# A change to a kernel

A Trainium2 kernel in raw Bass. Each change is traced through the code before it is run; then its result is given, and at the end why.

## The inputs

From the reference program:

~~~python
kernel_name = 'mk_rec_standalone_d1_rec_r8_e2b2ad'
_drawn_inputs = setup_inputs
def setup_inputs(seed: int=0):
    np.random.seed(seed)
    _w = jnp.asarray
    def _rec_inputs():
        import jax
        import jax.numpy as jnp
        _rk = jax.random.key(seed)
        r_query = -0.00154741 + 1.00114 * jax.random.normal(jax.random.fold_in(_rk, 1), (1024, 128), jnp.float32)
        r_keys = -0.00010897 + 0.999902 * jax.random.normal(jax.random.fold_in(_rk, 2), (1024, 200, 128), jnp.float32)
        r_mask = jax.random.randint(jax.random.fold_in(_rk, 3), (1024, 200), 0, 2, jnp.int32)
        return (r_query, r_keys, r_mask)
    r_query, r_keys, r_mask = _rec_inputs()
    def _L0_rec_setup():
        import jax, jax.numpy as jnp
        import numpy as np
        B, N, D = (256, 200, 128)
        H1, H2 = (256, 128)
        key = jax.random.key(seed)
        ks = jax.random.split(key, 6)
        query = jax.random.normal(ks[0], (B, D), dtype=jnp.float32)
        keys = jax.random.normal(ks[1], (B, N, D), dtype=jnp.float32)
        mask = jax.random.randint(ks[2], (B, N), 0, 2, dtype=jnp.int32)
        W1 = jax.random.normal(ks[3], (4 * D, H1), dtype=jnp.float32) / np.sqrt(4 * D)
        b1 = jnp.zeros((H1,), dtype=jnp.float32)
        W2 = jax.random.normal(ks[4], (H1, H2), dtype=jnp.float32) / np.sqrt(H1)
        b2 = jnp.zeros((H2,), dtype=jnp.float32)
        W3 = jax.random.normal(ks[5], (H2, 1), dtype=jnp.float32) / np.sqrt(H2)
        b3 = jnp.zeros((1,), dtype=jnp.float32)
        return {'query': query, 'keys': keys, 'mask': mask, 'W1': W1, 'b1': b1, 'W2': W2, 'b2': b2, 'W3': W3, 'b3': b3}
    _L0_rec_all = _L0_rec_setup()
    _L0_rec_in = {k: v for k, v in _L0_rec_all.items() if k in ('W1', 'b1', 'W2', 'b2', 'W3', 'b3')}
    del _L0_rec_all
    return {'r_query': r_query, 'r_keys': r_keys, 'r_mask': r_mask, 'L0_rec_W1': _L0_rec_in['W1'], 'L0_rec_b1': _L0_rec_in['b1'], 'L0_rec_W2': _L0_rec_in['W2'], 'L0_rec_b2': _L0_rec_in['b2'], 'L0_rec_W3': _L0_rec_in['W3'], 'L0_rec_b3': _L0_rec_in['b3']}
def setup_inputs(seed=0):
    import zlib
    import numpy as np
    out = dict(_drawn_inputs(seed))
    spreads = {'L0_rec_b1': (0.0, 0.1), 'L0_rec_b2': (0.0, 0.1)}
    factors = {}
    for name, (base, spread) in spreads.items():
        noise = np.random.default_rng([zlib.crc32(name.encode()), seed]).standard_normal(out[name].shape)
        drawn = base * np.exp(spread * noise) if base else spread * noise
        out[name] = jnp.asarray(drawn.astype(out[name].dtype))
    for name, factor in factors.items():
        out[name] = (out[name] * factor).astype(out[name].dtype)
    return out
~~~

## The kernel

This version passes the check below. Lines that stand in the diff are not repeated here, as marked.

~~~python
from contextlib import ExitStack
import concourse.bass as bass
from concourse import mybir
F32 = mybir.dt.float32
F32R = mybir.dt.float32r
I32 = mybir.dt.int32
ALU = mybir.AluOpType
ACT = mybir.ActivationFunctionType
AX_X = mybir.AxisListType.X
P = 128
MASKED_SCORE = -10000.0
LEAST_DENOMINATOR = 1e-12
PAIRS = 16
# ... lines 14 to 41 stand in the diff
    W = 2 * N_KEYS
    N_PAIRS = n_users // 2
    N_GROUPS = N_PAIRS // PAIRS
    GROUP_USERS = 2 * PAIRS
    N_ROUNDS = N_PAIRS // ROUND
# ... lines 47 to 53 stand in the diff
        def psum(name, shape):
            return ctx.enter_context(nc.psum_tensor(name, shape, F32))
        def sem(name):
# ... lines 57 to 92 stand in the diff
        kept_scores = sb("kept_scores", [P, W])
        masked_scores = sb("masked_scores", [P, 2, N_KEYS])
        exps = sb("exps", [P, 2, N_KEYS])
        kept_exps = sb("kept_exps", [P, 2, N_KEYS])
        top = sb("top", [P, 2])
        minus_top = sb("minus_top", [P, 2])
        exp_sum = sb("exp_sum", [P, 2])
# ... lines 100 to 124 stand in the diff
        hidden1_done = sem("hidden1_done")
        high1_done = sem("high1_done")
# ... lines 127 to 133 stand in the diff
        keep_done = sem("keep_done")
        fill_done = sem("fill_done")
        scores_read = sem("scores_read")
# ... lines 137 to 143 stand in the diff
            if not isinstance(value, int) or value > 0:
                eng.wait_ge(semaphore, value)
        def rounds(eng, body, lag_in_tail):
            body(0, ROUND, lambda t, lag: t >= lag)
            with eng.Fori(1, N_ROUNDS) as r:
                body(r, ROUND, lambda t, lag: True)
            if lag_in_tail:
                body(N_ROUNDS, lag_in_tail, lambda t, lag: t < lag)
        def starts_group(t, lag):
# ... lines 153 to 166 stand in the diff
                             keys_t[bass.ds(chunk, 1)].rearrange("o p n -> (o p) n")).then_inc(keys_loaded[c], 16)
# ... lines 168 to 191 stand in the diff
                    before = group - GROUPS_PER_ROUND
                    sp.wait_ge(hidden1_done, (before + 1) * PAIRS)
                    sp.wait_ge(weights_ready, (before + 1) * PAIRS)
                    load_users(group, g)
                    sp.wait_ge(keep_done, before + 1)
                    load_mask(group, g)
                    for n in range(CHUNKS_PER_GROUP):
                        c = g * CHUNKS_PER_GROUP + n
                        sp.wait_ge(pooled_done, before * PAIRS + (n + 1) * CHUNK)
                        load_keys(r * CHUNKS_PER_ROUND + c, c)
                    store(before, g)
            for g in range(GROUPS_PER_ROUND):
                group = N_GROUPS - GROUPS_PER_ROUND + g
                sp.wait_ge(pooled_done, (group + 1) * PAIRS)
                store(group, g)
            for g in range(GROUPS_PER_ROUND):
                sp.wait_ge(out_stored[g], 16 * N_ROUNDS)
# ... lines 209 to 223 stand in the diff
                    if active(t, LAG_SPLIT1):
                        low1(first + (t - LAG_SPLIT1), t)
            def low1(pair, t):
                b = (t - LAG_SPLIT1) % HIDDEN1_BUFS
                pool.wait_ge(high1_done, pair + 1)
                wait(pool, layer2_done, pair - HIDDEN1_BUFS + 1)
                nc.gpsimd.tensor_tensor(hidden1_low[:, b], hidden1[:, b], hidden1_high[:, b].bitcast(F32),
                                        ALU.subtract).then_inc(low1_done, 1)
# ... lines 232 to 252 stand in the diff
                    for s in range(2):
                        user = 2 * at + s
# ... lines 255 to 385 stand in the diff
                if at == 0:
                    wait(dve, out_stored[g], (r + (0 if t >= LAG_POOL else -1)) * 16)
                dve.wait_ge(spread_done, pair + 1)
                wait(dve, pooled_done, pair - 1)
                for s in range(2):
                    user = 2 * at + s
                    last = nc.vector.scalar_tensor_tensor(
                        out=product[:, at % 2, s], in0=keys[:, in_round, s * N_KEYS:(s + 1) * N_KEYS], scalar=1.0,
                        in1=spread_ps[:, s * N_KEYS:(s + 1) * N_KEYS], op0=ALU.mult, op1=ALU.mult,
                        accum_out=pooled[:, g, user:user + 1])
                last.then_inc(pooled_done, 1)
# ... lines 397 to 404 stand in the diff
                    if active(t, LAG_POOL):
                        pool_keys(first + (t - LAG_POOL), t, r)
                    if active(t, LAG_SPLIT1):
                        high1(first + (t - LAG_SPLIT1), t)
                    if active(t, 0):
# ... lines 410 to 427 stand in the diff
                if in_round % CHUNK == 0:
# ... lines 429 to 434 stand in the diff
                                                user_weights[:, b, s, h * P:(h + 1) * P],
                                                keys[:, in_round, s * N_KEYS:(s + 1) * N_KEYS],
# ... lines 437 to 470 stand in the diff
                    if active(t, LAG_LAYER1):
                        layer1(first + (t - LAG_LAYER1), t, r)
                    if active(t, LAG_LAYER2):
# ... lines 474 to 480 stand in the diff
    import numpy as np
    import concourse.bacc as bacc
    from concourse.bass_utils import run_bass_kernel_spmd
    keys = np.asarray(r_keys)
    n_users, n_keys, d = keys.shape
# ... lines 486 to 501 stand in the diff
    nc = bacc.Bacc("TRN2", target_bir_lowering=False, num_devices=1)
    args = [nc.dram_tensor(name, a.shape, mybir.dt.from_np(a.dtype), kind="ExternalInput").ap()
            for name, a in arrays.items()]
    out = nc.dram_tensor("out", (n_users // group_users, d, group_users), F32, kind="ExternalOutput").ap()
    target_attention_kernel(nc, *args, out)
    got = run_bass_kernel_spmd(nc, [arrays], core_ids=[0]).results[0]["out"]
    return np.ascontiguousarray(np.asarray(got).transpose(0, 2, 1)).reshape(n_users, d)
~~~

## The check

Each version is built for the chip and then run in the instruction-level simulator with its race detector on. The run must end, and the outputs must be finite and agree with the reference within bounds. A version can fail by a data race, a semaphore race, a deadlock, NaN or inf, wrong values, a read of memory that it has not written, or a refusal by the build. The simulator fills memory that was never written with NaN and refuses most reads of bytes that still belong to an earlier tile.

## Change 1, to the kernel above

~~~diff
--- before.py
+++ after.py
@@ -14,28 +14,28 @@
 GROUPS_PER_ROUND = 2
 ROUND = PAIRS * GROUPS_PER_ROUND
 CHUNK = 2
-LOW_ROW = 64
+TILE = 32
+TILES = P // TILE
+ROWS = PAIRS // TILES
 LAG_LAYER1 = 2
 LAG_HIDDEN1 = 2
 LAG_SPLIT1 = 3
 LAG_LAYER2 = 5
 LAG_HIDDEN2 = 5
-LAG_HIDDEN2_LOW = 6
-LAG_SCORE = 7
-LAG_TOP = PAIRS + LAG_SCORE
-LAG_EXP = LAG_TOP
-LAG_SUMS = LAG_TOP + 1
-LAG_HIGH_PROBS = LAG_TOP + 2
-LAG_LOW_PROBS = LAG_TOP + 3
-LAG_SPREAD = LAG_TOP + 4
+LAG_SCORE = 6
+LAG_SCORES_READ = PAIRS + LAG_SCORE
+LAG_TOP = LAG_SCORES_READ + 1
+LAG_SUMS = LAG_SCORES_READ + 2
+LAG_PROBS = LAG_SCORES_READ + 3
+LAG_SPREAD = LAG_SCORES_READ + 4
 LAG_POOL = LAG_SPREAD + 1
 WEIGHT_BUFS = 4
 HIDDEN1_BUFS = 4
-HIDDEN2_BUFS = 4
-def target_attention_kernel(nc, keys_t, query_t, mask, w1, b1, w2, b2, w3_column, w3_row, b3, out):
+HIDDEN2_BUFS = 8
+def target_attention_kernel(nc, keys_t, query_t, mask, w1, b1, w2, b2, w3, b3, out):
     n_chunks, _, chunk_columns = keys_t.shape
     n_users = query_t.shape[1]
-    N_KEYS = mask.shape[1] // 2
+    N_KEYS = mask.shape[-1] // 2
     H1 = w1.shape[1]
     H2 = w2.shape[1]
     HALVES = H1 // P
@@ -47,7 +47,9 @@
     CHUNKS_PER_ROUND = ROUND // CHUNK
     CHUNKS_PER_GROUP = PAIRS // CHUNK
     assert H2 == P and chunk_columns == CHUNK * W and n_chunks * CHUNK == N_PAIRS
-    assert N_ROUNDS * ROUND == N_PAIRS and PAIRS <= LOW_ROW
+    assert N_ROUNDS * ROUND == N_PAIRS
+    assert ROUND % HIDDEN1_BUFS == ROUND % HIDDEN2_BUFS == ROUND % WEIGHT_BUFS == PAIRS % TILES == 0
+    assert 2 * ROWS <= TILE
     with ExitStack() as ctx:
         def sb(name, shape, dt=F32):
             return ctx.enter_context(nc.sbuf_tensor(name, shape, dt))
@@ -57,36 +59,27 @@
             return ctx.enter_context(nc.semaphore(name))
         w1_sb = sb("w1_sb", [P, 4, H1])
         bias_weights = sb("bias_weights", [P, H1])
-        key_weights = sb("key_weights", [P, H1])
         w2_sb = sb("w2_sb", [P, HALVES, H2])
-        w2_scaled = sb("w2_scaled", [P, HALVES, H2])
         w2_high = sb("w2_high", [P, HALVES, H2], F32R)
         w2_low = sb("w2_low", [P, HALVES, H2], F32R)
-        w3_bc = sb("w3_bc", [P, H2])
-        w3_bc_negative = sb("w3_bc_negative", [P, H2])
-        w3_bc_size = sb("w3_bc_size", [P, H2])
-        w3_col = sb("w3_col", [P, 1])
-        w3_col_negative = sb("w3_col_negative", [P, 1])
-        w3_col_size = sb("w3_col_size", [P, 1])
-        w3_above = sb("w3_above", [P, 1])
-        w3_below = sb("w3_below", [P, 1])
         b1_sb = sb("b1_sb", [P, HALVES])
         b2_sb = sb("b2_sb", [P, 1])
-        b2_scaled = sb("b2_scaled", [P, 1])
         b3_sb = sb("b3_sb", [P, 1])
-        sign_window = sb("sign_window", [P, PAIRS + P], F32R)
-        selector_f = sb("selector_f", [P, PAIRS, P])
-        selector = sb("selector", [P, PAIRS, P], F32R)
-        per_user = sb("per_user", [P, N_GROUPS, 1 + HALVES, GROUP_USERS])
+        w3_window = sb("w3_window", [P, ROWS + TILE])
+        selector_f = sb("selector_f", [P, ROWS, TILES, P])
+        selector = sb("selector", [P, ROWS, TILES, P], F32R)
+        low_table = sb("low_table", [P, TILES, ROWS])
+        minus_low_row = sb("minus_low_row", [P, 1])
+        all_queries = sb("all_queries", [P, n_users])
+        all_biases = sb("all_biases", [P, N_GROUPS, HALVES, GROUP_USERS])
         keys = sb("keys", [P, ROUND, W])
-        user_cols = sb("user_cols", [P, GROUPS_PER_ROUND, 1 + HALVES, GROUP_USERS])
+        user_queries = sb("user_queries", [P, GROUPS_PER_ROUND, GROUP_USERS])
+        user_biases = sb("user_biases", [P, GROUPS_PER_ROUND, HALVES, GROUP_USERS])
         user_weights = sb("user_weights", [P, WEIGHT_BUFS, 2, H1])
         hidden1 = sb("hidden1", [P, HIDDEN1_BUFS, HALVES, W])
         hidden1_high = sb("hidden1_high", [P, HIDDEN1_BUFS, HALVES, W], F32R)
         hidden1_low = sb("hidden1_low", [P, HIDDEN1_BUFS, HALVES, W], F32R)
         hidden2 = sb("hidden2", [P, HIDDEN2_BUFS, W])
-        hidden2_high = sb("hidden2_high", [P, HIDDEN2_BUFS, W], F32R)
-        hidden2_low = sb("hidden2_low", [P, HIDDEN2_BUFS, W], F32R)
         mask_int = sb("mask_int", [P, GROUPS_PER_ROUND, W], I32)
         keep = sb("keep", [P, GROUPS_PER_ROUND, W])
         fill = sb("fill", [P, GROUPS_PER_ROUND, W])
@@ -100,25 +93,33 @@
         kept_sum = sb("kept_sum", [P, 2])
         denominator = sb("denominator", [P, 2])
         inverse = sb("inverse", [P, 2])
+        values = sb("values", [P, 2, N_KEYS])
+        values_high = sb("values_high", [P, W], F32R)
         probs = sb("probs", [P, GROUPS_PER_ROUND, W], F32R)
         product = sb("product", [P, 2, 2, N_KEYS])
         pooled = sb("pooled", [P, GROUPS_PER_ROUND, GROUP_USERS])
         layer1_ps = psum("layer1_ps", [P, 2, HALVES, 512])
-        layer2_ps = psum("layer2_ps", [P, 2, 512])
+        layer2_ps = psum("layer2_ps", [P, 512])
         score_ps = psum("score_ps", [P, 512])
         spread_ps = psum("spread_ps", [P, 512])
+        key_weights = psum("key_weights", [P, 512])
+        w1_loaded = sem("w1_loaded")
+        queries_all_loaded = sem("queries_all_loaded")
         consts_loaded = sem("consts_loaded")
+        w3_loaded = sem("w3_loaded")
         keys_loaded = [sem(f"keys_loaded{c}") for c in range(CHUNKS_PER_ROUND)]
-        users_loaded = [sem(f"users_loaded{g}") for g in range(GROUPS_PER_ROUND)]
+        queries_loaded = [sem(f"queries_loaded{g}") for g in range(GROUPS_PER_ROUND)]
+        biases_loaded = [sem(f"biases_loaded{g}") for g in range(GROUPS_PER_ROUND)]
         mask_loaded = [sem(f"mask_loaded{g}") for g in range(GROUPS_PER_ROUND)]
         out_stored = [sem(f"out_stored{g}") for g in range(GROUPS_PER_ROUND)]
-        setup_step = sem("setup_step")
+        window_cleared = sem("window_cleared")
         first_weights_ready = sem("first_weights_ready")
         bias_product_done = sem("bias_product_done")
         bias_done = sem("bias_done")
         masks_cleared = sem("masks_cleared")
         selector_step = sem("selector_step")
         selector_ready = sem("selector_ready")
+        w2_high_ready = sem("w2_high_ready")
         consts_ready = sem("consts_ready")
         weights_ready = sem("weights_ready")
         layer1_done = sem("layer1_done")
@@ -127,7 +128,6 @@
         low1_done = sem("low1_done")
         layer2_done = sem("layer2_done")
         hidden2_done = sem("hidden2_done")
-        low2_done = sem("low2_done")
         scores_done = sem("scores_done")
         spread_done = sem("spread_done")
         pooled_done = sem("pooled_done")
@@ -137,7 +137,9 @@
         masked_done = sem("masked_done")
         top_step = sem("top_step")
         exps_done = sem("exps_done")
-        probs_step = sem("probs_step")
+        sums_step = sem("sums_step")
+        values_done = sem("values_done")
+        high_probs_done = sem("high_probs_done")
         probs_done = sem("probs_done")
         block = ctx.enter_context(nc.Block())
         def wait(eng, semaphore, value):
@@ -153,14 +155,24 @@
             return (t - lag) % PAIRS == 0
         def slot(t, lag, n):
             return (t - lag) % n
+        def tile_and_row(at):
+            return at % TILES, at // TILES
+        def scored(r, t, lag, back=0):
+            return r * (ROUND // TILES) + (t - lag - back) // TILES + 1
+        BIAS_PARTS = 2
+        bias_banks = [[layer1_ps[:, 1, h, :] for h in range(HALVES)], [score_ps[:], spread_ps[:]]]
+        part_groups = N_GROUPS // BIAS_PARTS
         @block.sync
         def _(sp):
             def load_users(group, g):
-                sp.dma_start(user_cols[:, g], per_user[:, bass.ds(group, 1)].rearrange("p o a b -> p (o a) b")
-                             ).then_inc(users_loaded[g], 16)
+                sp.dma_start(user_queries[:, g], all_queries[:, bass.ds(group * GROUP_USERS, GROUP_USERS)]
+                             ).then_inc(queries_loaded[g], 16)
+                sp.dma_start(user_biases[:, g], all_biases[:, bass.ds(group, 1)].rearrange("p o a b -> p (o a) b")
+                             ).then_inc(biases_loaded[g], 16)
             def load_mask(group, g):
-                for row in (0, LOW_ROW):
-                    sp.dma_start(mask_int[row:row + PAIRS, g], mask[bass.ds(group * PAIRS, PAIRS), :]
+                for q in range(TILES):
+                    sp.dma_start(mask_int[TILE * q:TILE * q + 2 * ROWS, g],
+                                 mask[bass.ds(group, 1), q].rearrange("o p n -> (o p) n")
                                  ).then_inc(mask_loaded[g], 16)
             def load_keys(chunk, c):
                 sp.dma_start(keys[:, c * CHUNK:(c + 1) * CHUNK].rearrange("p a b -> p (a b)"),
@@ -168,24 +180,16 @@
             def store(group, g):
                 sp.dma_start(out[bass.ds(group, 1)].rearrange("o p n -> (o p) n"), pooled[:, g]
                              ).then_inc(out_stored[g], 16)
-            sp.dma_start(w1_sb[:], w1.rearrange("(a p) h -> p a h", p=P)).then_inc(consts_loaded, 16)
-            sp.dma_start(per_user[:, :, 0, :], query_t.rearrange("p (g u) -> p g u", u=GROUP_USERS)
-                         ).then_inc(consts_loaded, 16)
-            sp.dma_start(b1_sb[:], b1).then_inc(consts_loaded, 16)
-            sp.dma_start(w2_sb[:], w2.rearrange("(a p) h -> p a h", p=P)).then_inc(consts_loaded, 16)
-            sp.dma_start(w3_bc[:], w3_row.to_broadcast([P, H2])).then_inc(consts_loaded, 16)
-            sp.dma_start(w3_col[:], w3_column).then_inc(consts_loaded, 16)
-            sp.dma_start(b2_sb[:], b2).then_inc(consts_loaded, 16)
-            sp.dma_start(b3_sb[:], b3.to_broadcast([P, 1])).then_inc(consts_loaded, 16)
-            load_keys(0, 0)
-            sp.wait_ge(bias_done, 2 * HALVES)
+            sp.dma_start(w1_sb[:], w1.rearrange("(a p) h -> p a h", p=P)).then_inc(w1_loaded, 16)
+            sp.dma_start(all_queries[:], query_t).then_inc(queries_all_loaded, 16)
+            for c in range(CHUNKS_PER_GROUP):
+                load_keys(c, c)
             sp.wait_ge(masks_cleared, 1)
-            for g in range(GROUPS_PER_ROUND):
-                load_users(g, g)
-                load_mask(g, g)
-                for c in range(g * CHUNKS_PER_GROUP, (g + 1) * CHUNKS_PER_GROUP):
-                    if c:
-                        load_keys(c, c)
+            load_mask(0, 0)
+            for c in range(CHUNKS_PER_GROUP, CHUNKS_PER_ROUND):
+                load_keys(c, c)
+            load_mask(1, 1)
+            sp.wait_ge(bias_done, BIAS_PARTS * HALVES)
             with sp.Fori(1, N_ROUNDS) as r:
                 for g in range(GROUPS_PER_ROUND):
                     group = r * GROUPS_PER_ROUND + g
@@ -209,15 +213,17 @@
         @block.gpsimd
         def _(pool):
             nc.gpsimd.memset(mask_int[:], 0).then_inc(masks_cleared, 1)
-            nc.gpsimd.memset(selector_f[:], 0.0).then_inc(selector_step, 1)
+            nc.gpsimd.memset(selector_f[:], 0.0)
+            nc.gpsimd.memset(low_table[:], 0.0).then_inc(selector_step, 1)
             pool.wait_ge(selector_step, 1)
+            rows = [[-1, ROWS], [-TILE, TILES], [0, P]]
+            nc.gpsimd.affine_select(out=low_table[:], in_=low_table[:], compare_op=ALU.not_equal, fill=-1.0,
+                                    base=-ROWS, pattern=[[-TILE, TILES], [-1, ROWS]], channel_multiplier=1)
             nc.gpsimd.affine_select(out=selector_f[:], in_=selector_f[:], compare_op=ALU.not_equal, fill=1.0,
-                                    base=0, pattern=[[-1, PAIRS], [0, P]], channel_multiplier=1
-                                    ).then_inc(selector_step, 1)
+                                    base=0, pattern=rows, channel_multiplier=1).then_inc(selector_step, 1)
             pool.wait_ge(selector_step, 2)
             nc.gpsimd.affine_select(out=selector_f[:], in_=selector_f[:], compare_op=ALU.not_equal, fill=1.0,
-                                    base=-LOW_ROW, pattern=[[-1, PAIRS], [0, P]], channel_multiplier=1
-                                    ).then_inc(selector_ready, 1)
+                                    base=-ROWS, pattern=rows, channel_multiplier=1).then_inc(selector_ready, 1)
             def body(r, steps, active):
                 first = r * ROUND
                 for t in range(steps):
@@ -232,21 +238,30 @@
             rounds(pool, body, LAG_SPLIT1)
         @block.scalar
         def _(act):
-            act.wait_ge(consts_loaded, 16 * 8)
-            for n in range(2):
+            for to, src in ((b1_sb[:], b1), (w2_sb[:], w2.rearrange("(a p) h -> p a h", p=P)), (b2_sb[:], b2),
+                            (b3_sb[:], b3.to_broadcast([P, 1]))):
+                act.dma_start(to, src).then_inc(consts_loaded, 16)
+            act.wait_ge(window_cleared, 1)
+            for column in (ROWS, 2 * ROWS):
+                act.dma_start(w3_window[:, column:column + 1], w3).then_inc(w3_loaded, 16)
+            act.wait_ge(consts_loaded, 16 * 4)
+            for n in range(BIAS_PARTS):
                 for h in range(HALVES):
                     act.wait_ge(bias_product_done, n * HALVES + h + 1)
                     nc.scalar.activation(
-                        per_user[:, n * N_GROUPS // 2:(n + 1) * N_GROUPS // 2, 1 + h, :],
-                        layer1_ps[:, n, h, :].rearrange("p (g u) -> p g u", u=GROUP_USERS),
+                        all_biases[:, n * part_groups:(n + 1) * part_groups, h, :],
+                        bias_banks[n][h].rearrange("p (g u) -> p g u", u=GROUP_USERS),
                         ACT.Identity, bias=b1_sb[:, h:h + 1]).then_inc(bias_done, 1)
-            act.wait_ge(consts_ready, 1)
+            act.wait_ge(bias_done, BIAS_PARTS * HALVES)
             def hidden_layer1(pair, t, r):
                 b, ps = (t - LAG_HIDDEN1) % HIDDEN1_BUFS, slot(t, LAG_HIDDEN1, 2)
                 in_round = (t - LAG_HIDDEN1) % ROUND
                 g, at = in_round // PAIRS, in_round % PAIRS
-                if at == 0:
-                    wait(act, users_loaded[g], (r + (1 if t >= LAG_HIDDEN1 else 0)) * 16)
+                own_round = r if t >= LAG_HIDDEN1 else r - 1
+                in_first = isinstance(own_round, int) and own_round == 0
+                biases = all_biases[:, g] if in_first else user_biases[:, g]
+                if at == 0 and not in_first:
+                    act.wait_ge(biases_loaded[g], own_round * 16)
                 act.wait_ge(layer1_done, pair + 1)
                 wait(act, low1_done, pair - HIDDEN1_BUFS + 1)
                 for h in range(HALVES):
@@ -255,131 +270,117 @@
                         last = nc.scalar.activation(
                             hidden1[:, b, h, s * N_KEYS:(s + 1) * N_KEYS],
                             layer1_ps[:, ps, h, s * N_KEYS:(s + 1) * N_KEYS],
-                            ACT.Relu, bias=user_cols[:, g, 1 + h, user:user + 1])
+                            ACT.Relu, bias=biases[:, h, user:user + 1])
                 last.then_inc(hidden1_done, 1)
-            def hidden_layer2(pair, t):
-                b, ps = (t - LAG_HIDDEN2) % HIDDEN2_BUFS, slot(t, LAG_HIDDEN2, 2)
+            def hidden_layer2(pair, t, r):
+                b = slot(t, LAG_HIDDEN2, HIDDEN2_BUFS)
                 act.wait_ge(layer2_done, pair + 1)
-                wait(act, scores_done, pair - HIDDEN2_BUFS + 1)
-                nc.scalar.activation(hidden2[:, b], layer2_ps[:, ps, 0:W], ACT.Relu, bias=b2_scaled[:, 0:1])
-                nc.scalar.activation(hidden2_high[:, b], layer2_ps[:, ps, 0:W], ACT.Relu,
-                                     bias=b2_scaled[:, 0:1]).then_inc(hidden2_done, 1)
+                wait(act, scores_done, scored(r, t, LAG_HIDDEN2, HIDDEN2_BUFS))
+                nc.scalar.activation(hidden2[:, b], layer2_ps[:, 0:W], ACT.Relu, bias=b2_sb[:, 0:1]
+                                     ).then_inc(hidden2_done, 1)
             def exponentials(group):
                 act.wait_ge(top_step, group * 2 + 2)
-                wait(act, probs_done, group)
+                wait(act, sums_step, group * 3)
                 for s in range(2):
                     last = nc.scalar.activation(exps[:, s], masked_scores[:, s], ACT.Exp,
                                                 bias=minus_top[:, s:s + 1], accum_out=exp_sum[:, s:s + 1])
                 last.then_inc(exps_done, 1)
+            def make_values(group):
+                act.wait_ge(sums_step, group * 3 + 3)
+                wait(act, probs_done, group)
+                for s in range(2):
+                    last = nc.scalar.activation(values[:, s], kept_exps[:, s], ACT.Copy, scale=inverse[:, s:s + 1])
+                last.then_inc(values_done, 1)
             def body(r, steps, active):
                 first = r * ROUND
                 for t in range(steps):
                     if active(t, LAG_HIDDEN1):
                         hidden_layer1(first + (t - LAG_HIDDEN1), t, r)
                     if active(t, LAG_HIDDEN2):
-                        hidden_layer2(first + (t - LAG_HIDDEN2), t)
-                    if starts_group(t, LAG_EXP) and active(t, LAG_EXP):
-                        exponentials(r * GROUPS_PER_ROUND + (t - LAG_EXP) // PAIRS)
-            rounds(act, body, LAG_EXP + 1)
+                        hidden_layer2(first + (t - LAG_HIDDEN2), t, r)
+                    if starts_group(t, LAG_TOP) and active(t, LAG_TOP):
+                        exponentials(r * GROUPS_PER_ROUND + (t - LAG_TOP) // PAIRS)
+                    if starts_group(t, LAG_SUMS) and active(t, LAG_SUMS):
+                        make_values(r * GROUPS_PER_ROUND + (t - LAG_SUMS) // PAIRS)
+            rounds(act, body, LAG_SUMS + 1)
         @block.vector
         def _(dve):
-            steps_done = [0]
-            def then_wait(instruction):
-                steps_done[0] += 1
-                instruction.then_inc(setup_step, 1)
-                dve.wait_ge(setup_step, steps_done[0])
-            dve.wait_ge(consts_loaded, 16 * 8)
-            nc.vector.tensor_tensor(bias_weights[:], w1_sb[:, 0], w1_sb[:, 2], ALU.add
+            nc.vector.memset(w3_window[:], 0.0).then_inc(window_cleared, 1)
+            dve.wait_ge(w1_loaded, 16)
+            nc.vector.tensor_tensor(bias_weights[:], w1_sb[:, 0], w1_sb[:, 2], ALU.add)
+            nc.vector.tensor_tensor(key_weights[:, 0:H1], w1_sb[:, 1], w1_sb[:, 2], ALU.subtract
                                     ).then_inc(first_weights_ready, 1)
-            nc.vector.tensor_tensor(key_weights[:], w1_sb[:, 1], w1_sb[:, 2], ALU.subtract)
-            nc.vector.tensor_scalar(w3_bc_negative[:], w3_bc[:], -1.0, None, ALU.mult)
-            nc.vector.tensor_scalar(w3_above[:], w3_col[:], 0.0, None, ALU.is_gt)
-            nc.vector.tensor_scalar(w3_below[:], w3_col[:], 0.0, None, ALU.is_lt)
-            nc.vector.memset(sign_window[:].bitcast(mybir.dt.uint32), 0)
-            then_wait(nc.vector.tensor_scalar(w3_col_negative[:], w3_col[:], -1.0, None, ALU.mult))
-            nc.vector.tensor_tensor(w3_bc_size[:], w3_bc[:], w3_bc_negative[:], ALU.max)
-            nc.vector.tensor_tensor(sign_window[:, PAIRS:PAIRS + 1], w3_above[:], w3_below[:], ALU.subtract)
-            nc.vector.tensor_tensor(sign_window[:, PAIRS + LOW_ROW:PAIRS + LOW_ROW + 1], w3_above[:], w3_below[:],
-                                    ALU.subtract)
-            then_wait(nc.vector.tensor_tensor(w3_col_size[:], w3_col[:], w3_col_negative[:], ALU.max))
-            nc.vector.tensor_tensor(b2_scaled[:], b2_sb[:], w3_col_size[:], ALU.mult)
-            for h in range(HALVES):
-                last = nc.vector.tensor_tensor(w2_scaled[:, h], w2_sb[:, h], w3_bc_size[:], ALU.mult)
-            then_wait(last)
-            then_wait(nc.vector.tensor_copy(w2_high[:], w2_scaled[:]))
-            nc.vector.tensor_tensor(w2_low[:], w2_scaled[:], w2_high[:].bitcast(F32), ALU.subtract)
-            dve.wait_ge(selector_ready, 1)
-            nc.vector.tensor_copy(selector[:], selector_f[:]).then_inc(consts_ready, 1)
-            dve.wait_ge(consts_ready, 1)
+            dve.wait_ge(queries_all_loaded, 16)
+            dve.wait_ge(first_weights_ready, 1)
+            def finish_constants():
+                dve.wait_ge(consts_loaded, 16 * 4)
+                nc.vector.tensor_copy(w2_high[:], w2_sb[:]).then_inc(w2_high_ready, 1)
+                dve.wait_ge(w2_high_ready, 1)
+                nc.vector.tensor_tensor(w2_low[:], w2_sb[:], w2_high[:].bitcast(F32), ALU.subtract)
+                dve.wait_ge(selector_ready, 1)
+                nc.vector.tensor_reduce(minus_low_row[:], low_table[:].rearrange("p q i -> p (q i)"), AX_X, ALU.add)
+                nc.vector.tensor_copy(selector[:], selector_f[:]).then_inc(consts_ready, 1)
             def weights(pair, t, r):
                 b = t % WEIGHT_BUFS
                 g, at = t // PAIRS, t % PAIRS
-                if at == 0:
-                    wait(dve, users_loaded[g], r * 16 + 16)
+                in_first = isinstance(r, int)
+                queries = all_queries[:, g * GROUP_USERS:(g + 1) * GROUP_USERS] if in_first else user_queries[:, g]
+                if at == 0 and not in_first:
+                    dve.wait_ge(queries_loaded[g], r * 16)
                 wait(dve, layer1_done, pair - WEIGHT_BUFS + 1)
                 for s in range(2):
                     user = 2 * at + s
                     last = nc.vector.scalar_tensor_tensor(
-                        out=user_weights[:, b, s], in0=w1_sb[:, 3], scalar=user_cols[:, g, 0, user:user + 1],
-                        in1=key_weights[:], op0=ALU.mult, op1=ALU.add)
+                        out=user_weights[:, b, s], in0=w1_sb[:, 3], scalar=queries[:, user:user + 1],
+                        in1=key_weights[:, 0:H1], op0=ALU.mult, op1=ALU.add)
                 last.then_inc(weights_ready, 1)
             def high1(pair, t):
                 b = (t - LAG_SPLIT1) % HIDDEN1_BUFS
                 dve.wait_ge(hidden1_done, pair + 1)
                 wait(dve, layer2_done, pair - HIDDEN1_BUFS + 1)
                 nc.vector.tensor_copy(hidden1_high[:, b], hidden1[:, b]).then_inc(high1_done, 1)
-            def low2(pair, t):
-                b = (t - LAG_HIDDEN2_LOW) % HIDDEN2_BUFS
-                dve.wait_ge(hidden2_done, pair + 1)
-                wait(dve, scores_done, pair - HIDDEN2_BUFS + 1)
-                nc.vector.tensor_tensor(hidden2_low[:, b], hidden2[:, b], hidden2_high[:, b].bitcast(F32),
-                                        ALU.subtract).then_inc(low2_done, 1)
             def convert_mask(r, g):
                 group = r * GROUPS_PER_ROUND + g
-                wait(dve, mask_loaded[g], r * 32 + 32)
+                wait(dve, mask_loaded[g], (r + 1) * 16 * TILES)
                 nc.vector.tensor_scalar(keep[:, g], mask_int[:, g], 0.0, None, ALU.is_gt).then_inc(keep_done, 1)
                 dve.wait_ge(keep_done, group + 1)
                 nc.vector.tensor_scalar(fill[:, g], keep[:, g], -1.0, -MASKED_SCORE, ALU.add, ALU.mult
                                         ).then_inc(fill_done, 1)
-            def softmax_top(group, g):
-                dve.wait_ge(scores_done, (group + 1) * PAIRS)
+            def read_scores(group, g):
+                dve.wait_ge(scores_done, (group + 1) * ROWS)
                 nc.vector.scalar_tensor_tensor(out=kept_scores[:], in0=score_ps[:, 0:W], scalar=b3_sb[:, 0:1],
                                                in1=keep[:, g], op0=ALU.add, op1=ALU.mult).then_inc(scores_read, 1)
                 dve.wait_ge(scores_read, group + 1)
                 dve.wait_ge(fill_done, group + 1)
                 nc.vector.tensor_tensor(masked_scores[:].rearrange("p s n -> p (s n)"), kept_scores[:], fill[:, g],
                                         ALU.add).then_inc(masked_done, 1)
+            def find_top(group, g):
                 dve.wait_ge(masked_done, group + 1)
                 nc.vector.tensor_reduce(top[:], masked_scores[:], AX_X, ALU.max).then_inc(top_step, 1)
                 dve.wait_ge(top_step, group * 2 + 1)
                 nc.vector.tensor_scalar(minus_top[:], top[:], -1.0, None, ALU.mult).then_inc(top_step, 1)
             def sums(group, g):
                 dve.wait_ge(exps_done, group + 1)
+                wait(dve, values_done, group)
                 for s in range(2):
                     last = nc.vector.scalar_tensor_tensor(
                         out=kept_exps[:, s], in0=exps[:, s], scalar=1.0, in1=keep[:, g, s * N_KEYS:(s + 1) * N_KEYS],
                         op0=ALU.mult, op1=ALU.mult, accum_out=kept_sum[:, s:s + 1])
-                last.then_inc(probs_step, 1)
-                dve.wait_ge(probs_step, group * 4 + 1)
+                last.then_inc(sums_step, 1)
+                dve.wait_ge(sums_step, group * 3 + 1)
                 nc.vector.scalar_tensor_tensor(out=denominator[:], in0=exp_sum[:], scalar=LEAST_DENOMINATOR,
-                                               in1=kept_sum[:], op0=ALU.mult, op1=ALU.max).then_inc(probs_step, 1)
-                dve.wait_ge(probs_step, group * 4 + 2)
-                nc.vector.reciprocal(inverse[:], denominator[:]).then_inc(probs_step, 1)
-            def high_probs(group, g):
-                dve.wait_ge(probs_step, group * 4 + 3)
+                                               in1=kept_sum[:], op0=ALU.mult, op1=ALU.max).then_inc(sums_step, 1)
+                dve.wait_ge(sums_step, group * 3 + 2)
+                nc.vector.reciprocal(inverse[:], denominator[:]).then_inc(sums_step, 1)
+            def make_probs(group, g):
+                dve.wait_ge(values_done, group + 1)
+                values_row = values[:].rearrange("p s n -> p (s n)")
+                nc.vector.tensor_copy(values_high[:], values_row).then_inc(high_probs_done, 1)
+                dve.wait_ge(high_probs_done, group + 1)
                 wait(dve, spread_done, (group - GROUPS_PER_ROUND + 1) * PAIRS)
-                for s in range(2):
-                    last = nc.vector.tensor_scalar(probs[:, g, s * N_KEYS:(s + 1) * N_KEYS], kept_exps[:, s],
-                                                   inverse[:, s:s + 1], None, ALU.mult)
-                last.then_inc(probs_step, 1)
-            def low_probs(group, g):
-                dve.wait_ge(probs_step, group * 4 + 4)
-                for s in range(2):
-                    low = probs[LOW_ROW:P, g, s * N_KEYS:(s + 1) * N_KEYS]
-                    last = nc.vector.scalar_tensor_tensor(
-                        out=low, in0=kept_exps[LOW_ROW:P, s], scalar=inverse[LOW_ROW:P, s:s + 1],
-                        in1=low.bitcast(F32), op0=ALU.mult, op1=ALU.subtract)
-                last.then_inc(probs_done, 1)
+                nc.vector.scalar_tensor_tensor(out=probs[:, g], in0=values_high[:].bitcast(F32),
+                                               scalar=minus_low_row[:, 0:1], in1=values_row,
+                                               op0=ALU.mult, op1=ALU.add).then_inc(probs_done, 1)
             def pool_keys(pair, t, r):
                 in_round = (t - LAG_POOL) % ROUND
                 g, at = in_round // PAIRS, in_round % PAIRS
@@ -397,8 +398,8 @@
             def body(r, steps, active):
                 first = r * ROUND
                 for t in range(steps):
-                    for part, lag in ((softmax_top, LAG_TOP), (sums, LAG_SUMS), (high_probs, LAG_HIGH_PROBS),
-                                      (low_probs, LAG_LOW_PROBS)):
+                    for part, lag in ((read_scores, LAG_SCORES_READ), (find_top, LAG_TOP), (sums, LAG_SUMS),
+                                      (make_probs, LAG_PROBS)):
                         if starts_group(t, lag) and active(t, lag):
                             groups = (t - lag) // PAIRS
                             part(r * GROUPS_PER_ROUND + groups, groups % GROUPS_PER_ROUND)
@@ -410,18 +411,19 @@
                         weights(first + t, t, r)
                         if t % PAIRS == PAIRS // 2:
                             convert_mask(r, t // PAIRS)
-                    if active(t, LAG_HIDDEN2_LOW):
-                        low2(first + (t - LAG_HIDDEN2_LOW), t)
+                        if t == 1 and isinstance(r, int):
+                            finish_constants()
             rounds(dve, body, LAG_POOL)
         @block.tensor
         def _(pe):
             pe.wait_ge(first_weights_ready, 1)
-            for n in range(2):
+            pe.wait_ge(queries_all_loaded, 16)
+            part_users = n_users // BIAS_PARTS
+            for n in range(BIAS_PARTS):
                 for h in range(HALVES):
-                    nc.tensor.matmul(layer1_ps[:, n, h, :], bias_weights[:, h * P:(h + 1) * P],
-                                     per_user[:, n * N_GROUPS // 2:(n + 1) * N_GROUPS // 2, 0, :],
+                    nc.tensor.matmul(bias_banks[n][h], bias_weights[:, h * P:(h + 1) * P],
+                                     all_queries[:, n * part_users:(n + 1) * part_users],
                                      start=True, stop=True).then_inc(bias_product_done, 1)
-            pe.wait_ge(bias_done, 2 * HALVES)
             def layer1(pair, t, r):
                 b, ps = (t - LAG_LAYER1) % WEIGHT_BUFS, slot(t, LAG_LAYER1, 2)
                 in_round = (t - LAG_LAYER1) % ROUND
@@ -429,6 +431,8 @@
                     wait(pe, keys_loaded[in_round // CHUNK], (r + (1 if t >= LAG_LAYER1 else 0)) * 16)
                 pe.wait_ge(weights_ready, pair + 1)
                 wait(pe, hidden1_done, pair - 1)
+                if isinstance(pair, int) and pair == 1:
+                    pe.wait_ge(bias_done, BIAS_PARTS * HALVES)
                 for h in range(HALVES):
                     for s in range(2):
                         last = nc.tensor.matmul(layer1_ps[:, ps, h, s * N_KEYS:(s + 1) * N_KEYS],
@@ -437,34 +441,39 @@
                                                 start=True, stop=True)
                 last.then_inc(layer1_done, 1)
             def layer2(pair, t):
-                b, ps = (t - LAG_LAYER2) % HIDDEN1_BUFS, slot(t, LAG_LAYER2, 2)
+                b = slot(t, LAG_LAYER2, HIDDEN1_BUFS)
                 parts = [(w, x, h) for h in range(HALVES) for w, x in
                          ((w2_high, hidden1_high), (w2_low, hidden1_high), (w2_high, hidden1_low))]
                 pe.wait_ge(low1_done, pair + 1)
-                wait(pe, hidden2_done, pair - 1)
+                if isinstance(pair, int) and pair == 0:
+                    pe.wait_ge(consts_ready, 1)
+                wait(pe, hidden2_done, pair)
                 for n, (w, x, h) in enumerate(parts):
-                    last = nc.tensor.matmul(layer2_ps[:, ps, 0:W], w[:, h], x[:, b, h],
+                    last = nc.tensor.matmul(layer2_ps[:, 0:W], w[:, h], x[:, b, h],
                                             start=(n == 0), stop=(n == len(parts) - 1))
                 last.then_inc(layer2_done, 1)
             def score(pair, t, r):
-                b = (t - LAG_SCORE) % HIDDEN2_BUFS
-                at = (t - LAG_SCORE) % PAIRS
-                if at == 0:
+                row = (t - LAG_SCORE) % PAIRS // TILES
+                if row == 0:
                     wait(pe, scores_read, r * GROUPS_PER_ROUND + (t - LAG_SCORE) // PAIRS)
-                pe.wait_ge(low2_done, pair + 1)
-                signs = sign_window[:, PAIRS - at:PAIRS - at + P]
-                nc.tensor.matmul(score_ps[:, 0:W], signs, hidden2_high[:, b], start=(at == 0), stop=False)
-                nc.tensor.matmul(score_ps[:, 0:W], signs, hidden2_low[:, b], start=False,
-                                 stop=(at == PAIRS - 1)).then_inc(scores_done, 1)
+                pe.wait_ge(hidden2_done, pair + 1)
+                if isinstance(pair, int) and pair == TILES - 1:
+                    pe.wait_ge(w3_loaded, 16 * 2)
+                for q in range(TILES):
+                    b = slot(t, LAG_SCORE + TILES - 1 - q, HIDDEN2_BUFS)
+                    last = nc.tensor.matmul(score_ps[TILE * q:TILE * (q + 1), 0:W],
+                                            w3_window[:, ROWS - row:ROWS - row + TILE], hidden2[:, b],
+                                            start=(row == 0), stop=(row == ROWS - 1))
+                last.then_inc(scores_done, 1)
             def spread(pair, t, r):
                 in_round = (t - LAG_SPREAD) % ROUND
                 g, at = in_round // PAIRS, in_round % PAIRS
+                q, row = tile_and_row(at)
                 if at == 0:
                     pe.wait_ge(probs_done, r * GROUPS_PER_ROUND + (t - LAG_SPREAD) // PAIRS + 1)
                 wait(pe, pooled_done, pair)
-                nc.tensor.matmul(spread_ps[:, 0:W], selector[:, at], probs[:, g], start=True, stop=True
+                nc.tensor.matmul(spread_ps[:, 0:W], selector[:, row, q], probs[:, g], start=True, stop=True
                                  ).then_inc(spread_done, 1)
-            pe.wait_ge(consts_ready, 1)
             def body(r, steps, active):
                 first = r * ROUND
                 for t in range(steps):
@@ -474,7 +483,7 @@
                         layer2(first + (t - LAG_LAYER2), t)
                     if active(t, LAG_SPREAD):
                         spread(first + (t - LAG_SPREAD), t, r)
-                    if active(t, LAG_SCORE):
+                    if (t - LAG_SCORE) % TILES == TILES - 1 and active(t, LAG_SCORE):
                         score(first + (t - LAG_SCORE), t, r)
             rounds(pe, body, LAG_SPREAD)
 def kernel(r_query, r_keys, r_mask, L0_rec_W1, L0_rec_b1, L0_rec_W2, L0_rec_b2, L0_rec_W3, L0_rec_b3):
@@ -486,16 +495,17 @@
     chunk_users = 2 * CHUNK
     group_users = 2 * PAIRS
     keys_t = keys.reshape(n_users // chunk_users, chunk_users, n_keys, d).transpose(0, 3, 1, 2)
+    masks = np.asarray(r_mask).reshape(n_users // group_users, ROWS, TILES, 2 * n_keys).transpose(0, 2, 1, 3)
+    masks = np.concatenate([masks, masks], axis=2)
     arrays = {
         "keys_t": keys_t.reshape(n_users // chunk_users, d, chunk_users * n_keys),
         "query_t": np.asarray(r_query).T,
-        "mask": np.asarray(r_mask).reshape(n_users // 2, 2 * n_keys),
+        "mask": masks,
         "w1": np.asarray(L0_rec_W1),
         "b1": np.asarray(L0_rec_b1).reshape(-1, P).T,
         "w2": np.asarray(L0_rec_W2),
         "b2": np.asarray(L0_rec_b2).reshape(P, 1),
-        "w3_column": np.asarray(L0_rec_W3).reshape(P, 1),
-        "w3_row": np.asarray(L0_rec_W3).reshape(1, P),
+        "w3": np.asarray(L0_rec_W3).reshape(P, 1),
         "b3": np.asarray(L0_rec_b3).reshape(1, 1),
     }
     arrays = {name: np.ascontiguousarray(a) for name, a in arrays.items()}
~~~

### Trace

1. Diff hunks, in order.
   - Constants: TILE=32, TILES=4, ROWS=4; LAG_SCORE=6, scores read 22, top 23, sums 24, probs 25, spread 26, pool 27; HIDDEN2_BUFS=8.
   - Buffers: w3 scaling, `hidden2_high` and `hidden2_low` go; `w3_window`, `low_table`, `all_queries`, `all_biases`, `user_queries`, `user_biases`, `values`, `values_high` come. `key_weights` moves to PSUM; `layer2_ps` shrinks to one bank.
   - Semaphores: split load semaphores, `sums_step`, `values_done`, `high_probs_done`.
   - SP: round 0 loads no per-user columns; mask goes to four 32-row tiles.
   - Pool: `low_table` and a four-dimensional selector.
   - ACT: constant DMAs, bias banks, biases chosen by round, `make_values`.
   - DVE: `finish_constants`, softmax split, probs from `values_high`.
   - PE: bias banks, one layer2 bank, score in four column tiles.
   - Host: mask layout, single `w3`.

2. PSUM space. `layer1_ps` takes 2*2 banks of 2 KiB; layer2, score, spread and `key_weights` take one each. The total is 8, exactly the 8 banks available. DVE writes F32 to `key_weights`, a 4-byte dtype, and its later use has one PSUM tensor input (`in1`), which the Trainium skill's PSUM page allows. SBUF shrinks in several places and the largest tensor stays `keys` at 51200 bytes.

3. Bias setup. N_PAIRS=512, N_GROUPS=32, `part_users`=512, one bank per product. Part 0 uses `layer1_ps[:, 1, h, :]`, part 1 the score and spread banks. Could pair 1 of layer1 overwrite them early? `pair == 1` waits for `bias_done` 4; pair 0 uses slot 0, which no bias product touched. Score and spread are issued later. `all_queries` is covered by `pe.wait_ge(queries_all_loaded, 16)`.

4. Pool constants. The wait on `selector_step` 1 sits on the second memset; the GPSIMD queue is FIFO per core, and a completion joins all cores, so the first memset is done too. `low_table` is -1 at p = 32q+4+i, so its sum is -1 on low rows and 0 elsewhere. The selector has ones at 32q+i and 32q+4+i. Both agree with `tile_and_row`.

5. Window. Columns 4 and 8 hold w3. For row 0 the slice 4:36 puts them at 0 and 4; for row 3 the slice 1:33 puts them at 3 and 7. The memset precedes the DMAs by `window_cleared`, and the first score (pair 3) waits `w3_loaded` 32, both DMAs in full.

6. Score. At t=9, pair=3, row 0, slots (9-9+q)%8 = 0..3. `hidden2_done` 4 covers them. Each `start` clears only its own 32-partition quadrant, so four groups in one bank do not disturb each other. At t=25, row 0 waits `scores_read` 1. In the loop at t=1, (-5)%16//4=2, continuing the row before. At t=21 the fourth score of group 0 raises `scores_done` to 4, which `read_scores` at t=22 awaits.

7. Reuse of `hidden2`. `scored(r, t, 5, 8)` at r=0, t=13 gives 1: pair 8 takes slot 0 after pairs 0 to 3 are scored. At r=1, t=0 it is 8+(-13)//4+1 = 5, pair 27 against slot 3, last used by pair 19 in the fifth score. No cycle: that score needs only pairs up to 19.

8. Softmax hand-off. ACT at 23 needs `top_step` 2 from DVE at 23; DVE at 24 needs `exps_done`; ACT at 24 needs `sums_step` 3; DVE at 25 needs `values_done`; PE spread at 26 needs `probs_done`. Reuse: `values` waits `probs_done`, `kept_exps` and `inverse` wait `values_done`, `exps` waits `sums_step`. Unused rows have keep 0, denominator 2e-10 and values 0, so they stay finite.

9. Mask. The host array is [32, 4, 8, 400], ordered group, tile, row with rows repeated. Four DMAs of 16 per round meet `(r + 1) * 16 * TILES`. The next set is issued after `keep_done`, so increments do not mix.

10. Queries in round 0. `weights` has lag 0, so `in_first = isinstance(r, int)` is true for all t=0..31 of `body(0, ...)`, and these read `all_queries`. From r=1, `queries_loaded[g]` is awaited at `r * 16`. SP's first load into each `user_queries[:, g]` gives exactly 16. This part holds.

11. Biases in round 0. `hidden_layer1` has lag 2. In `body(0, ...)` t=2..31 covers pairs 0..29; `own_round` is the int 0 and `all_biases[:, g]` is read. Who handles pairs 30 and 31? They fall in `with eng.Fori(1, N_ROUNDS) as r`, trip r=1, at t=0 and t=1.

12. There `own_round = r if t >= LAG_HIDDEN1 else r - 1`. `r` is a loop value, so `r - 1` is not a Python int although it equals 0 at run time. `in_first = isinstance(own_round, int) and own_round == 0` is therefore false, and `biases` becomes `user_biases[:, g]`. With in_round=(0-2)%32=30, g=1 and at=14; t=1 gives at=15. `if at == 0` is not met, so no wait is issued either.

13. Has anything filled `user_biases[:, 1]` by then? Its only writer is `load_users`. The initial calls `load_users(g, g)` were removed, and with them the round-0 fill. The first write of slot 1 is in SP's loop at r=1, g=1, group=3, before=1, behind `sp.wait_ge(hidden1_done, (before + 1) * PAIRS)`, which is 32. `hidden1_done` reaches 32 only after pair 31 has read its bias. So the read always comes first: columns 28..31 of both halves are unwritten, hence NaN. The order is fixed, so this is no race and no deadlock.

14. Later trips. At r=2, t=0, the same code reads slot 1 as loaded for round 1, which is right. The tail has `own_round` = 15, an int but not 0, and reads `user_biases` properly. The fault is confined to pairs 30 and 31 (users 60 to 63), but it is met on every run.

15. Effect. The bias enters `relu(x + NaN)` and flows into `hidden1`, then hidden2, the score rows and the softmax. A contraction over partitions in the spread would carry it further, since 0*NaN in the selector product is NaN.

16. Remaining places. `finish_constants` waits four constant DMAs and `selector_ready`, and PE waits `consts_ready` at layer2 pair 0. It follows weights for pair 1, and layer1 pair 0 does not need it, so no cycle forms. ACT Copy with a per-partition scale fits the scale operand of an ACTIVATE.

17. Weighing. Nothing before r=1 looks faulty. The certain failure is the bias read for pairs 30 and 31 from `user_biases[:, 1]` before its first fill. In raw SBUF that unwritten read shows itself as the NaN fill entering the activation, so the forecast is NaN on the way, with an unwritten-memory report (G) as the alternative naming of the same fault.

Verdict before the run: it produces NaN or inf (chance of passing: 4 in 100).

### Result

The version read memory that it had not written, or went out of bounds.

~~~text
RuntimeError: Attempt to read data for sbuf tensor user_biases (id: 23) accessed memory that's uninitialized
~~~

## Trying a fix

Steps 11 to 13 found this fault; the message's `user_biases` is the unfilled tensor that pairs 30 and 31 read. A repair must fill slot 1 for group 1 and order the reads; using that slot from pair 16 lets the existing `at == 0` wait cover both pairs.

~~~diff
--- before.py
+++ after.py
@@ -191,4 +191,5 @@
             load_mask(1, 1)
             sp.wait_ge(bias_done, BIAS_PARTS * HALVES)
+            sp.dma_start(user_biases[:, 1], all_biases[:, 1]).then_inc(biases_loaded[1], 16)
             with sp.Fori(1, N_ROUNDS) as r:
                 for g in range(GROUPS_PER_ROUND):
@@ -259,8 +260,8 @@
                 g, at = in_round // PAIRS, in_round % PAIRS
                 own_round = r if t >= LAG_HIDDEN1 else r - 1
-                in_first = isinstance(own_round, int) and own_round == 0
+                in_first = isinstance(own_round, int) and own_round == 0 and g == 0
                 biases = all_biases[:, g] if in_first else user_biases[:, g]
                 if at == 0 and not in_first:
-                    act.wait_ge(biases_loaded[g], own_round * 16)
+                    act.wait_ge(biases_loaded[g], (own_round + g) * 16)
                 act.wait_ge(layer1_done, pair + 1)
                 wait(act, low1_done, pair - HIDDEN1_BUFS + 1)
~~~

Pair 16 waits for 16 on `biases_loaded[1]`, so pairs 16 to 31 read loaded columns. The next load follows `hidden1_done` 32, hence every read of the first fill. Slot 1 now has one extra load, which `own_round + g` counts; slot 0 keeps its counts. No buffer is added. The main risk is a second fault in the softmax or the tiled score, hidden until now, but their waits and layouts agree on paper. Chance of passing: 85 in 100.

The patched version passed the check.

The pass confirms that `user_biases[:, 1]` is filled before pairs 16 to 31 read it and that the counts `(own_round + g) * 16` hold in the simulator; the patched version was not run on a chip. The patch cures the fault. The words "A repair must fill slot 1" before the diff are too strict: any repair by which the bytes that pairs 30 and 31 read as bias are the right ones, written first, would do. The patch gives up the direct read of `all_biases` for group 1 in round 0, at the price of one more load. `weights` has lag 0 and needs no such mend.

## Why change 1 failed

The rule, that bytes must be written before they are read, comes from the message. Before the change, `load_users(g, g)` ran for both slots once `bias_done` was complete, and the wait on `users_loaded[g]` at `at == 0` counted that round-0 load. On a chip, by the code, users 60 to 63 would get whatever bytes SBUF held as bias (not run).

The trace in hindsight. The cause was found, and steps 11 to 13 decided it. Step 17 is false where it says the unwritten read "shows itself as the NaN fill entering the activation": the simulator refused the read itself, so the spread of NaN in step 15 was never reached. Step 17 did name that report as an alternative for the same fault. The `scored` values 1 and 5, window columns 3 and 7, and users 60 to 63 recount correctly. The patched version keeps the score, softmax, mask and PSUM lines of steps 2 to 9, and its pass supports those closings in the simulator. No second fault showed.

To carry over. When a first round gets its own buffer through a Python-time test, follow the lagged iterations that spill into the first trip of the hardware loop: there `r - 1` is not an int, so check that the buffer chosen instead was filled for that round.
